# A change to a kernel

A Trainium2 kernel in raw Bass. Each change is traced through the code before it is run; then its result is given, and at the end why.

## The inputs

From the reference program:

~~~python
kernel_name = 'mk_flamingo_gated_d4_seqx_r4_6a131f'
~~~

The reference program's inputs, by name, type and shape:

~~~text
x: float32 [16, 256, 256]
ctx_1024: float32 [16, 256, 256]
mask_BxS2_bk1: bool [16, 256]
g_xattn: float32 [4]
g_ffn: float32 [4]
L0_xattn_Wq: float32 [256, 256]
L0_xattn_Wk: float32 [256, 256]
L0_xattn_Wv: float32 [256, 256]
L0_xattn_Wo: float32 [256, 256]
L0_xattn_lambda_q1: float32 [8]
L0_xattn_lambda_k1: float32 [8]
L0_xattn_lambda_q2: float32 [8]
L0_xattn_lambda_k2: float32 [8]
L0_xattn_subln_w: float32 [16]
L0_ffn_cn_w1: float32 [256, 256]
L0_ffn_cn_b1: float32 [256]
L0_ffn_cn_w2: float32 [256, 128]
L0_ffn_cn_b2: float32 [128]
L0_ffn_cn_w3: float32 [128, 64]
L0_ffn_cn_b3: float32 [64]
L0_ffn_cn_w4: float32 [64, 1]
L0_ffn_cn_b4: float32 [1]
L0_ffn_gc_w1: float32 [256, 128]
L0_ffn_gc_b1: float32 [128]
L0_ffn_gc_w2: float32 [128, 64]
L0_ffn_gc_b2: float32 [64]
L0_ffn_gc_w3: float32 [64, 1]
L0_ffn_gc_b3: float32 [1]
L0_ffn_adaptive_range: float32 [1]
L1_xattn_Wq: float32 [256, 512]
L1_xattn_Wkv: float32 [256, 1024]
L1_xattn_Wo: float32 [512, 256]
L1_xattn_ln_x_g: float32 [256]
L1_xattn_ln_x_b: float32 [256]
L1_xattn_ln_l_g: float32 [256]
L1_xattn_ln_l_b: float32 [256]
L1_xattn_ln_o_g: float32 [256]
L1_xattn_ln_o_b: float32 [256]
L1_ffn_router_w: float32 [256, 8]
L1_ffn_router_b: float32 [8]
L1_ffn_routed_w1: float32 [8, 256, 128]
L1_ffn_routed_w3: float32 [8, 256, 128]
L1_ffn_routed_w2: float32 [8, 128, 256]
L1_ffn_shared_w1: float32 [2, 256, 128]
L1_ffn_shared_w3: float32 [2, 256, 128]
L1_ffn_shared_w2: float32 [2, 128, 256]
L2_xattn_Wq: float32 [256, 256]
L2_xattn_bq: float32 [256]
L2_xattn_Wk: float32 [256, 256]
L2_xattn_bk: float32 [256]
L2_xattn_Wv: float32 [256, 256]
L2_xattn_bv: float32 [256]
L2_xattn_Wo: float32 [256, 256]
L2_xattn_bo: float32 [256]
L2_ffn_q_w: float32 [256, 256]
L2_ffn_q_b: float32 [256]
L2_ffn_k_w: float32 [256, 128]
L2_ffn_k_b: float32 [128]
L2_ffn_v_w: float32 [256, 128]
L2_ffn_v_b: float32 [128]
L2_ffn_o_w: float32 [256, 256]
L2_ffn_o_b: float32 [256]
L2_ffn_router_w: float32 [256, 8]
L2_ffn_router_b: float32 [8]
L2_ffn_w1: float32 [8, 256, 512]
L2_ffn_b1: float32 [8, 512]
L2_ffn_w2: float32 [8, 512, 256]
L2_ffn_b2: float32 [8, 256]
L3_xattn_Wq: float32 [256, 256]
L3_xattn_bq: float32 [256]
L3_xattn_Wk: float32 [256, 256]
L3_xattn_bk: float32 [256]
L3_xattn_Wv: float32 [256, 256]
L3_xattn_bv: float32 [256]
L3_ffn_w1: float32 [1024, 256]
L3_ffn_b1: float32 [1024]
L3_ffn_w2: float32 [256, 1024]
L3_ffn_b2: float32 [256]
~~~

## The kernel

This version passes the check below. Parts that the changes do not touch are left out, as marked.

~~~python
from contextlib import ExitStack
import numpy as np
import concourse.bass as bass
from concourse import mybir
P = 128
BATCH, T, D = 16, 256, 256
SLOTS = 2
PASSES = BATCH // SLOTS
TT = T // P
FC = D // P
EPS = 1e-5
LAMBDA_INIT = 0.8 - 0.6 * float(np.exp(-0.3 * 12))
L1_HEADS, L1_DIM = 8, 64
L1_KEYS = 2 * T
KT = L1_KEYS // P
MOE1, MOE1_ROUTED, MOE1_COLS = 10, 8, 2 * 128 + 2 * 128 + 256
MOE2, MOE2_COLS = 8, 2 * 512 + 4 * 256
STREAM_COLS = 2 * MOE2_COLS
RING1, RING2 = STREAM_COLS // MOE1_COLS, 2
EXPS = 2
RSQRT_MAGIC = float(0x5F3759DF)
MASKED = 3.0e38
# ... lines 23 to 32 left out
U8 = mybir.dt.uint8
RESIDENT = [
    ("l0_wq", 512), ("l0_wk", 512), ("l0_wv", 512), ("l0_wo", 512),
# ... lines 36 to 42 stand in the diff
    ("l2_bo", 256), ("ones8", 1), ("ones16", 1),
# ... lines 44 to 52 stand in the diff
    def __init__(self, name, heads, dim, v_of, group):
        self.name, self.heads, self.dim, self.v_of = name, heads, dim, v_of
        self.rows = group
# ... lines 56 to 70 left out
L1 = HeadPlan("l1", L1_HEADS, L1_DIM, lambda h: h, 0)
# ... lines 72 to 75 left out
SIGNALS = {
    "s_ctxT": ("ctxT",), "s_xt": ("l0.ln", "f0.ln", "l1.cln", "l1.ln", "f1.ln", "l2.ln", "f2.ln", "l3.ln", "f3.ln"), "s_ms": ("l0.norm",),
    "s_xb": ("l2.bias",), "s_vinit": ("l0.init", "l1.init", "l2.init", "f2.init", "l3.init"),
    "s_xnT": ("l0.xT", "f0.xT", "f1.xT", "l2.xT", "f2.xT", "l3.xT", "f3.xT"),
# ... lines 80 to 82 left out
    "s_mT": ("l1.shift", "l3.shift"), "s_P": ("l0.exp", "l1.exp", "l2.exp", "f2.exp"), "s_P3": ("l3.exp",),
    "s_pv": ("l0.pv", "l1.pv", "l2.pv", "f2.pv"), "s_back": ("l0.back", "l1.back", "l2.back", "f2.back"),
    "s_o": ("l0.norm",), "s_aT": ("l0.oT", "l1.oT", "l2.oT", "f2.oT"),
# ... lines 86 to 92 stand in the diff
}
READ = {
    "ctxT": "s_ctxT", **{n: "s_xnT" for n in SIGNALS["s_xnT"]}, **{n: "s_lo" for n in SIGNALS["s_lo"]},
# ... lines 96 to 98 left out
    **{n: "s_aT" for n in SIGNALS["s_aT"]}, **{n: "s_xadd" for n in SIGNALS["s_xadd"]}, "f0.g1": "s_g", "f0.g2": "s_g", "f0.g3": "s_g",
    "f0.h1": "s_hid", "f0.h2": "s_hid", "f0.h3": "s_hid", "f0.t": "s_tht", "f0.cT": "s_cT", "l1.cT": "s_kvT", "l1.xT": "s_kvT",
# ... lines 101 to 104 left out
def steps_of(s, *names):
    return [(n.split(":")[0], s, int(n.split(":")[1]) if ":" in n else 0) for n in names]
def scores(plan, s):
    n = plan.name
    return [(n + ".max", s, u) for u in range(plan.units)] + [(n + ".shift", s, c) for c in range(plan.shifts)]
def values(plan, s):
    n, steps, backs = plan.name, [], 0
    for u in range(plan.units + 1):
        if u < plan.units:
            steps.append((n + ".exp", s, u))
        if u:
            steps.append((n + ".pv", s, u - 1))
        if u > 1 and (u - 1) // plan.units_per_item // 4 > backs:
            steps.append((n + ".back", s, backs))
            backs += 1
    return steps + [(n + ".back", s, k) for k in range(backs, plan.backs)]
def experts(n, s, count):
    return [(f"{n}.{what}", s, e) for e in range(count) for what in ("up", "down")]
def slot_steps(s):
    cycles = [(f"f0.{n}", s, c) for c in (1, 2) for n in ("cT", "h1", "h2", "h3", "t", "turn")]
    return (
# ... lines 126 to 132 stand in the diff
                   "f2.q", "f2.qs:0", "f2.qs:1") + scores(F2, s) + values(F2, s)
        + steps_of(s, "l3.init", "f2.oT", "f2.mla", "f2.xs", "f2.lg", "f2.gate", "f2.cTr", "f2.b2") + experts("f2", s, MOE2)
        + steps_of(s, "l3.ln", "l3.xT", "l3.q", "l3.max", "l3.shift", "l3.exp", "l3.pv", "f3.ln", "f3.xT", "f3.h:0", "f3.h:1",
                   "f3.out"))
def context_steps(s):
    lists = [
        steps_of(s, "l0.init", "ctxT", "l0.k", "l0.v", "l0.ks:0", "l0.ks:1"),
        steps_of(s, "l1.cln", "l1.cT", "l1.kc", "l1.vc"),
# ... lines 141 to 160 left out
COUNT = {sem: numbered(steps_named(*names)) for sem, names in SIGNALS.items()}
# ... lines 162 to 166 left out
BEFORE = {"l1": L0, "l2": L1, "f2": L2, "l3": F2}
def build(nc, x_in, ctx_in, mask_in, resident_in, stage_in, moe1_in, moe2_in, out):
    with ExitStack() as ctx:
        def sb(name, shape, dt=F32):
            return ctx.enter_context(nc.sbuf_tensor(name, shape, dt))
        def sem(name):
# ... lines 173 to 179 stand in the diff
            return W_[name].rearrange("p (k n) -> p k n", k=k)
        sel8q, sel8k, sel16q, sel16k = (sb(n, [P, 2, P], F32R) for n in ("sel8q", "sel8k", "sel16q", "sel16k"))
        sel1 = sb("sel1", [P, L1_HEADS, P], BF16)
        sel3 = sb("sel3b", [P, P], BF16)
        w2q = sb("w2q", [P, 8, D], FP8)
        tg = sb("tg", [P, 8])
        nlam = sb("nlam", [P, 4])
# ... lines 187 to 197 stand in the diff
        tmp = sb("tmp", [P, 512])
        stats = sb("stats", [P, TT, 6])
        mv = sb("mv", [P, TT, 2])
        ve = sb("ve", [P, 32])
        rs = sb("rs", [P, 32])
        nt = sb("nt", [P, 32])
        rc = sb("rc", [P, 32])
# ... lines 205 to 227 stand in the diff
            ob.append(sb(f"ob{s}", [P, 1024]))
            ob_hi.append(over(f"ob_hi{s}", [P, 4, T]))
            oth.append(sb(f"oth{s}", [P, 4, T]))
            oth_lo.append(over(f"oth_lo{s}", [P, 4, T]))
        mx = per_slot("mx", [P, TT, 32])
        mT = per_slot("mT", [P, T], BF16)
        gate = per_slot("gate", [P, TT, 8])
        rms = per_slot("rms", [P, 32])
# ... lines 236 to 241 left out
        s_res = sem("s_res")
        s_raw = [sem("s_raw0"), sem("s_raw1")]
        s_split_hi = sem("s_split_hi")
        s_split_lo = sem("s_split_lo")
        s_kept = [sem("s_kept0"), sem("s_kept1")]
        s_stage = sem("s_stage")
        s_setup = sem("s_setup")
        s_setup_act = sem("s_setup_act")
# ... lines 250 to 256 stand in the diff
            return S[name], COUNT[name][step, s, u]
        def full(eng, step, s, u=0):
            eng.wait_ge(S["s_wfull"], UNIT[step, s, u])
            return wbank[(UNIT[step, s, u] - 1) % 3]
        def by_heads(plan, s):
            return va[s][:, 0:1024].rearrange("p (k h d) -> p k h d", k=TT, h=16)
        def by_heads1(s):
            return va[s][:, :].rearrange("p (k h d) -> p k h d", k=KT, h=L1_HEADS)
        def tokens(buf, chunks=FC):
            return buf[:, 0:TT * chunks * P].rearrange("p (t c) -> p t c", t=TT)
        def spread_views(plan, buf, w, j):
            c = plan.shifts
# ... lines 269 to 274 stand in the diff
                    w[:, 512:768].rearrange("p (k n) -> p k n", k=1))
        def expert2(e):
            cols = slice(e % RING2 * MOE2_COLS, (e % RING2 + 1) * MOE2_COLS)
            return ksp[e % RING2][:, :, :].rearrange("p a t -> p (a t)"), stream_lo[:, cols]
        def split_buffers(e):
            i = e % 2
            return (va[i][:, 0:MOE2_COLS], ksp[i][:, :, :].rearrange("p a t -> p (a t)"), qsp[i][:, :, :].rearrange("p a t -> p (a t)"))
# ... lines 282 to 288 left out
        def _(pe):
# ... lines 290 to 296 left out
            def filled(mm):
                mm.then_inc(S["s_wfull"], 1)
# ... lines 299 to 319 left out
            def spread_attention(plan, what, s, u):
                st = plan.name
                if what in ("k", "q"):
# ... lines 323 to 325 left out
                    else:
                        pe.wait_ge(*after("s_xnT", st + ".xT", s))
# ... lines 328 to 360 left out
                elif what == "exp":
# ... lines 362 to 364 left out
                    for kt in range(TT):
                        for a in range(2):
                            c, b = plan.place(2 * u + a)
                            mm = pe.matmul(w[:, a * 512 + kt * T:a * 512 + (kt + 1) * T],
                                           ksp[s][b:b + plan.rows, c, kt * P:(kt + 1) * P],
                                           qsp[s][b:b + plan.rows, c, :], start=True, stop=True)
                    filled(mm)
# ... lines 372 to 377 stand in the diff
                        pe.wait_ge(*after("s_xt", "l1.ln", s))
                    filled(transpose_features(w, qz[s][:, 0:2, :] if what == "cT" else xt[s]))
                elif what == "q":
                    pe.wait_ge(*after("s_kvT", "l1.xT", s))
# ... lines 382 to 389 stand in the diff
                    wv = mat("l1_wkv", FC)[:, :, 512:1024]
                    o = 0 if what == "vc" else T
                    filled(by_tokens(w, kvT[s][:, :, o:o + T], wv, 512, FC))
                elif what == "max":
                    w = take("l1.max", s, u)
                    if u == 0:
                        pe.wait_ge(*after("s_qz", "l1.q", s))
# ... lines 397 to 405 stand in the diff
                    pe.wait_ge(*after("s_mp", "l1.shift", s))
                    filled(transpose_tokens(w, 1, lambda tt, j: mp1[:, tt, :]))
                elif what == "exp":
                    w = take("l1.exp", s, u)
                    if u == 0:
# ... lines 411 to 419 stand in the diff
                st = plan.name
                n = COUNT["s_P"][st + ".exp", s, u] - 1
                i = ITEM[st + ".pv", s, u - u % plan.units_per_item] - 1
                if plan.item_starts(u) and i >= 2:
                    pe.wait_ge(S["s_oT"], i - 1)
                if u == 0:
                    if plan is L1:
                        pe.wait_ge(*after("s_v1", "l1.vc", s))
                    pe.wait_ge(*(after("s_v1", "l1.vl", s) if plan is L1 else after("s_v", st + ".v", s)))
# ... lines 429 to 466 left out
            def ffn_0(what, s, c):
                w = take("f0." + what, s, c)
                if what == "g1":
                    pe.wait_ge(*after("s_gm", "f0.mean", s))
# ... lines 471 to 473 left out
                elif what == "g2":
                    pe.wait_ge(*after("s_g", "f0.g1", s))
                    mm = pe.matmul(w[0:64, 0:1], W_["gc_w2"], gsm[s][:, 2:3], start=True, stop=True)
                elif what == "g3":
                    pe.wait_ge(*after("s_gw", "f0.g3", s))
                    mm = pe.matmul(w[:, 0:1], qz[s][0:64, 4, 0:P], W_["gc_w3"][0:64, :], start=True, stop=True)
                elif what == "cT":
                    pe.wait_ge(*after("s_cur", "f0.turn", s, c - 1))
                    mm = transpose_features(w, tokens(ob[s]) if c == 1 else xt[s])
                elif what == "h1":
                    pe.wait_ge(*(after("s_cT", "f0.cT", s, c) if c else after("s_xnT", "f0.xT", s)))
                    mm = by_features(w, mat("cn_w1", FC), xnT[s], 0, 2)
                elif what == "h2":
                    pe.wait_ge(*after("s_hid", "f0.h1", s, c))
                    mm = by_features(w, mat("cn_w2", FC), oth[s], 0, 1)
                elif what == "h3":
                    pe.wait_ge(*after("s_hid", "f0.h2", s, c))
                    mm = pe.matmul(w[0:64, 0:T], W_["cn_w3"], oth[s][:, 2, :], start=True, stop=True)
                elif what == "t":
                    pe.wait_ge(*after("s_hid", "f0.h3", s, c))
# ... lines 494 to 497 left out
            def ffn_1(what, s, e):
                w1, w3, w2 = expert1(e)
                w = take("f1." + what, s, e)
                if what == "lg":
                    pe.wait_ge(*after("s_xnT", "f1.xT", s))
# ... lines 503 to 510 left out
            def ffn_2(what, s, e):
# ... lines 512 to 529 left out
                elif what == "up":
                    pe.wait_ge(S[f"s_moe2_{e % RING2}"], 32 * (e // RING2 + 1))
# ... lines 532 to 548 left out
            def layer_3(what, s):
# ... lines 550 to 554 left out
                elif what == "q":
                    pe.wait_ge(*after("s_xnT", "l3.xT", s))
# ... lines 557 to 564 left out
                elif what == "exp":
                    pe.wait_ge(*after("s_mT", "l3.shift", s))
                    for kt in range(TT):
                        o = w[:, kt * T:(kt + 1) * T]
                        for k in range(FC):
                            pe.matmul(o, qz[s][:, 2 + k, kt * P:(kt + 1) * P], qz[s][:, k, :], start=(k == 0), stop=False)
# ... lines 571 to 574 left out
                    v3 = va[s][:, 0:TT * (D + 1)].rearrange("p (k n) -> p k n", k=TT)
                    mm = by_tokens(w, oth[s][:, 0:2, :], v3, D + 1, TT, stride=512)
                filled(mm)
# ... lines 578 to 583 stand in the diff
                    pe.wait_ge(*after("s_hq", "f3.h", s, 1))
                    hq = ob[s][:, 0:512].bitcast(FP8).rearrange("p (m t) -> p m t", m=8)
                    filled(by_tokens(w, hq, w2q, D, 8))
            pe.wait_ge(s_res, 16)
            pe.wait_ge(s_setup, 1)
            with pe.Fori(0, PASSES) as it:
                for step, s, u in SCHEDULE:
# ... lines 591 to 597 left out
                    elif what == "xT" and stage != "l1":
                        w = take(step, s)
                        pe.wait_ge(*after("s_xt", stage + ".ln", s))
# ... lines 601 to 623 left out
        def _(act):
            act.wait_ge(s_res, 16)
# ... lines 626 to 629 left out
            for e in range(MOE2):
                raw, hi, _ = split_buffers(e)
# ... lines 632 to 634 left out
                act.activation(hi, raw, ACT.Copy).then_inc(s_split_hi, 1)
            for n in range(2):
                act.wait_ge(s_kept[n], 32 * (MOE2 // 2))
            act.wait_ge(s_setup, 3)
            def evac(out_ap, in_ap, sig):
                act.activation(out_ap, in_ap, ACT.Copy).then_inc(S[sig], 1)
            def chunks_of(w, n=FC):
                return w[:, 0:n * T].rearrange("p (c t) -> p c t", c=n)
# ... lines 643 to 672 left out
            def exps(plan, s, u):
# ... lines 674 to 677 left out
                scale = {"l0": 8 ** -0.5, "l1": 1.0 / L1_DIM, "l2": 0.25, "f2": 8 ** -0.5}[plan.name]
                act.activation(pt[:, n % EXPS, :], w[:, :], ACT.Exp, scale=scale).then_inc(S["s_P"], 1)
# ... lines 680 to 687 left out
            with act.Fori(0, PASSES) as it:
                for step, s, u in SCHEDULE:
# ... lines 690 to 711 left out
                    elif step == "f0.g3":
                        act.wait_ge(*after("s_g", "f0.g2", s))
                        act.activation(qz[s][0:64, 4, 0:P], onesf[0:64, :], ACT.Copy, scale=gsm[s][0:64, 3:4]).then_inc(S["s_gw"], 1)
                        w = full(act, step, s)
                        act.activation(gsm[s][:, 4:5], w[:, 0:1], ACT.Tanh, scale=0.5, bias=halfb[:, 1:2]).then_inc(S["s_g"], 1)
# ... lines 717 to 729 left out
                    elif step in ("l1.cT", "l1.xT"):
                        o, g, b = (0, "lnx_g", "lnx_b") if what == "cT" else (T, "lnl_g", "lnl_b")
                        w = full(act, step, s)
                        if what == "cT":
                            full(act, "l0.out", s)
                        for c in range(FC):
                            h = act.activation(kvT[s][:, c, o:o + T], w[:, c * T:(c + 1) * T], ACT.Identity,
                                               scale=W_[g][:, c:c + 1], bias=W_[b][:, c:c + 1])
# ... lines 738 to 749 stand in the diff
                        o = 0 if what == "vc" else TT
                        evac(by_heads1(s)[:, o:o + TT, :, 0:L1_DIM], w[:, :].rearrange("p (k h d) -> p k h d", k=TT, h=L1_HEADS), "s_v1")
                    elif step == "f1.gate":
                        act.wait_ge(*after("s_top", "f1.lg", s))
                        act.activation(gsm[s][:, 4:6], gsm[s][:, 2:4], ACT.Tanh, scale=0.5).then_inc(S["s_act"], 1)
# ... lines 755 to 767 left out
                    elif step in ("l3.q", "l3.k"):
                        o = 0 if what == "q" else 2
                        biased(qz[s][:, o:o + 2, :], full(act, step, s), W_["l3_b" + what], FC).then_inc(S["s_qk3"], 1)
# ... lines 771 to 779 left out
        def _(dve):
            chain = [0]
            def link(ins):
                chain[0] += 1
                ins.then_inc(S["s_dve"], 1)
                dve.wait_ge(S["s_dve"], chain[0])
# ... lines 786 to 802 left out
            def normalise(dst, src, twice=False):
# ... lines 804 to 807 left out
                if twice:
                    once = rc[:, 0:TT]
# ... lines 810 to 824 left out
            def spread_attention(plan, what, s, u):
# ... lines 826 to 851 left out
                elif what == "shift":
                    if u == 0:
# ... lines 854 to 861 left out
                        dve.tensor_tensor(g[:, :, :, aug + 1], hb, m, ALU.subtract).then_inc(S["s_mp"], 1)
                    w = full(dve, st + ".shift", s, u)
                    q = qsp[s][:, 4 * u:4 * u + 4, :]
                    dve.tensor_tensor(q, q.bitcast(F32), w[:, :].rearrange("p (c t) -> p c t", t=T), ALU.add).then_inc(S["s_qaug"], 1)
            def turn_maxima(step, s, heads, at):
# ... lines 867 to 869 left out
                dve.tensor_tensor(mp1[:, :, at + heads:at + 2 * heads], hb, m, ALU.subtract).then_inc(S["s_mp"], 1)
                w = full(dve, step, s)
                dve.tensor_copy(mT[s][:, :], w[:, 0:T]).then_inc(S["s_mT"], 1)
            def back(plan, s, k):
# ... lines 874 to 886 left out
                if plan is L0:
                    odd = rc[:, 0:32].rearrange("p (n two) -> p n two", two=2)[:, :, 1]
# ... lines 889 to 905 left out
            def turn0(s, cyc):
# ... lines 907 to 910 left out
                if cyc == 0:
                    dve.wait_ge(*after("s_g", "f0.g3", s))
                    link(dve.tensor_scalar(g[:, 5:6], g[:, 4:5], 0.7, None, ALU.mult))
                else:
                    dve.wait_ge(*after("s_cur", "f0.turn", s, cyc - 1))
                dve.wait_ge(*after("s_tht", "f0.t", s, cyc))
# ... lines 917 to 946 left out
            def gate1(s):
                g = gsm[s]
                at = g[:, 60:64]
# ... lines 950 to 960 left out
            def gate2(s):
                g = gsm[s]
                at, ex = g[:, 60:64], g[:, 16:32].rearrange("p (t n) -> p t n", t=TT)
                second = g[:, 32:48].rearrange("p (t n) -> p t n", t=TT)
# ... lines 965 to 971 left out
                link(dve.tensor_tensor(gate[s][:, :, :], gate[s][:, :, :], second, ALU.add))
                link(dve.tensor_tensor(gate[s][:, :, :], gate[s][:, :, :], ex, ALU.mult))
                link(dve.tensor_reduce(g[:, 4:6], gate[s][:, :, :], AX_X, ALU.add))
                link(dve.tensor_scalar(g[:, 4:6], g[:, 4:6], 1e-8, None, ALU.add))
                link(dve.reciprocal(g[:, 6:8], g[:, 4:6]))
                link(dve.tensor_scalar(g[:, 6:8], g[:, 6:8], tg[:, 6:7], 0.3, ALU.mult, ALU.mult))
                signal(dve.tensor_tensor(gate[s][:, :, :], gate[s][:, :, :], g[:, 6:8].unsqueeze(2).to_broadcast([P, TT, 8]), ALU.mult),
# ... lines 979 to 985 stand in the diff
            setup_chain = sem("s_setup_dve")
            count = [0]
            def once(ins):
                count[0] += 1
                ins.then_inc(setup_chain, 1)
                dve.wait_ge(setup_chain, count[0])
            lam = W_["lam"].rearrange("p (n d) -> p n d", n=4)
# ... lines 993 to 998 stand in the diff
            once(dve.tensor_copy(sel3[:, :], W_["sel3"]))
            once(dve.tensor_copy(b2h, W_["f3_b2"]))
            once(dve.tensor_copy(b2q, b2h))
            dve.wait_ge(s_stage, 16)
            sg = stream
            for j, t in enumerate((sel8q, sel8k, sel16q, sel16k)):
                once(dve.tensor_copy(t[:, :, :], sg[:, 256 * j:256 * j + 256].rearrange("p (a b) -> p a b", a=2)))
            once(dve.tensor_copy(sel1[:, :, :], sg[:, 1024:2048].rearrange("p (a b) -> p a b", a=8)))
# ... lines 1007 to 1015 left out
            dve.tensor_scalar(nlam[:, 0:1], nlam[:, 0:1], LAMBDA_INIT, None, ALU.subtract).then_inc(s_setup, 1)
            dve.wait_ge(s_setup, 3)
            for e in range(MOE2):
# ... lines 1019 to 1022 left out
                dve.tensor_tensor(lo, raw, hi.bitcast(F32), ALU.subtract).then_inc(s_split_lo, 1)
            with dve.Fori(0, PASSES) as it:
                for step, s, u in SCHEDULE:
                    stage, what = step.split(".") if "." in step else (step, "")
# ... lines 1027 to 1033 stand in the diff
                    elif what == "back":
                        back(PLANS[stage], s, u)
                    elif step == "l0.norm":
# ... lines 1037 to 1039 left out
                        link(dve.tensor_reduce(ve[:, :], y, AX_X, ALU.add))
                        link(dve.tensor_scalar(ve[:, :], ve[:, :], 1.0 / 16, EPS, ALU.mult, ALU.add))
# ... lines 1042 to 1045 left out
                    elif step == "f0.mean":
                        dve.wait_ge(*after("s_xnT", "f0.xT", s))
                        link(dve.tensor_reduce(gsm[s][:, 0:2], xnT[s][:, :, :], AX_X, ALU.add))
                        dve.tensor_scalar(gsm[s][:, 0:2], gsm[s][:, 0:2], 1.0 / T, None, ALU.mult).then_inc(S["s_gm"], 1)
                    elif step == "f0.turn":
                        turn0(s, u)
                    elif step == "f0.add":
                        dve.wait_ge(*after("s_cur", "f0.turn", s, 2))
                        link(dve.scalar_tensor_tensor(x[s][:, :, :], tokens(ob[s]), tg[:, 4:5], x[s][:, :, :], ALU.mult, ALU.add))
                    elif step == "l1.cln":
# ... lines 1056 to 1061 stand in the diff
                           .then_inc(S["s_mx"], 1)
                    elif step == "l1.shift":
                        dve.wait_ge(*after("s_mx", "l1.max", s, L1.units - 1))
                        turn_maxima(step, s, L1_HEADS, 0)
                    elif step == "l1.out":
                        out1(s)
                    elif step == "f1.lg":
                        g = gsm[s]
                        top = top_two(step, s, g[:, 16:32].rearrange("p (t n) -> p t n", t=TT), "r1_b")
                        dve.tensor_tensor(g[:, 2:4], top[:, :, 0], top[:, :, 1], ALU.subtract).then_inc(S["s_top"], 1)
# ... lines 1072 to 1085 left out
                    elif step == "f2.lg":
                        lg = gsm[s][:, 0:16].rearrange("p (t n) -> p t n", t=TT)
                        top = top_two(step, s, lg, "r2_b")
                        dve.tensor_tensor(lg, lg, top[:, :, 0:1].to_broadcast([P, TT, 8]), ALU.subtract).then_inc(S["s_top"], 1)
# ... lines 1090 to 1100 left out
                    elif step == "f2.up":
                        dve.wait_ge(*after("s_gelu2", step, s, u))
                        link(dve.tensor_copy(ob_hi[s][:, :, :], oth[s][:, :, :]))
                        dve.tensor_tensor(oth_lo[s][:, :, :], oth[s][:, :, :], ob_hi[s][:, :, :].bitcast(F32), ALU.subtract).then_inc(S["s_up2"], 1)
                    elif step == "f2.down":
                        add_to_x(step, s, u, lambda tt: gate[s][:, tt, u:u + 1])
                    elif step == "l3.v":
# ... lines 1108 to 1110 left out
                        dve.tensor_tensor(v3[:, :, 0:D], w[:, 0:512].rearrange("p (t c) -> p t c", t=TT),
                                          W_["l3_bv"].unsqueeze(1).to_broadcast([P, TT, D]), ALU.add).then_inc(S["s_v3"], 1)
# ... lines 1113 to 1132 left out
        def _(pool):
            chain = [0]
            def link(ins):
                chain[0] += 1
                ins.then_inc(S["s_pool"], 1)
                pool.wait_ge(S["s_pool"], chain[0])
# ... lines 1139 to 1152 left out
            pool.wait_ge(s_split_lo, MOE2)
            with pool.Fori(0, PASSES) as it:
                for step, s, u in SCHEDULE:
# ... lines 1156 to 1163 left out
                    elif step == "l2.bias":
                        pool.wait_ge(*after("s_xt", "l2.ln", s))
                        pool.tensor_tensor(x[s][:, :, :], x[s][:, :, :], l2bo.unsqueeze(1).to_broadcast([P, TT, D]), ALU.add)\
                            .then_inc(S["s_xb"], 1)
# ... lines 1168 to 1174 stand in the diff
                    hi, lo = split_buffers(e)[1:]
                    sp.wait_ge(s_split_lo, e - 1)
                    sp.dma_start(split[e - 2, 0], hi.bitcast(F32)).then_inc(s_kept[e % 2], 16)
                    sp.dma_start(split[e - 2, 1], lo.bitcast(F32)).then_inc(s_kept[e % 2], 16)
                sp.dma_start(split_buffers(e)[0], moe2_in[e]).then_inc(s_raw[e % 2], 16)
            for e in (MOE2 - 2, MOE2 - 1):
                hi, lo = split_buffers(e)[1:]
                sp.wait_ge(s_split_lo, e + 1)
                sp.dma_start(split[e, 0], hi.bitcast(F32)).then_inc(s_kept[e % 2], 16)
                sp.dma_start(split[e, 1], lo.bitcast(F32)).then_inc(s_kept[e % 2], 16)
            for n in range(2):
                sp.wait_ge(s_kept[n], 32 * (MOE2 // 2))
            sp.wait_ge(s_res, 16)
            sp.wait_ge(s_setup, 1)
            sp.sem_inc(s_out, 16 * SLOTS)
            with sp.Fori(0, PASSES) as it:
                def element(ap, s):
                    return ap[bass.ds(it * SLOTS + s, 1)]
                def used(step, e):
                    full(sp, step, 0, e)
# ... lines 1195 to 1200 stand in the diff
                    sp.dma_start(x[s][:, :, :], element(x_in, s).rearrange("o (t p) c -> p (o t) c", p=P)).then_inc(s_x[s], 16)
                    sp.dma_start(mrow[s][:, :], element(mask_in, s)).then_inc(s_x[s], 16)
                for e in range(MOE1):
# ... lines 1204 to 1209 stand in the diff
                    if e >= RING2:
                        used("f2.down", e - RING2)
                    else:
                        used("f1.down", max(f for f in range(MOE1) if f % RING1 * MOE1_COLS < (n + 1) * MOE2_COLS
                                            and (f % RING1 + 1) * MOE1_COLS > n * MOE2_COLS))
                    hi, lo = expert2(e)
                    sp.dma_start(lo.bitcast(F32), split[e, 1]).then_inc(S[f"s_moe2_{n}"], 16)
# ... lines 1217 to 1222 stand in the diff
                sp.wait_ge(s_pass_end, 4)
                for q in (*S.values(), s_pass_end):
                    sp.sem_clear(q)
                sp.sem_inc(s_go, 1)
            sp.wait_ge(s_out, 16 * SLOTS)
def _columns(w):
    k = w.shape[0] // P
# ... lines 1230 to 1245 left out
def _resident(a):
    f2q = a["L2_ffn_q_w"].reshape(D, 16, 16)[:, :, 0:8].reshape(D, P)
    f2qb = a["L2_ffn_q_b"].reshape(16, 16)[:, 0:8].reshape(P)
    half = np.zeros((P, 2), np.float32)
# ... lines 1250 to 1290 left out
    for rows, dim in ((32, 8), (64, 16)):
# ... lines 1292 to 1302 left out
def kernel(**inputs):
# ... lines 1304 to 1313 left out
    for name, v in arrays.items():
        v = np.ascontiguousarray(v)
        feed[f"in_{name}_dram"] = v
        args.append(nc.dram_tensor(f"in_{name}_dram", v.shape, _mybir.dt.from_np(v.dtype), kind="ExternalInput").ap())
    args.append(nc.dram_tensor("out_0_dram", (BATCH, T, D), F32, kind="ExternalOutput").ap())
# ... lines 1319 to 1321 left out
~~~

## The check

Each version is built for the chip and then run in the instruction-level simulator with its race detector on. The run must end, and the outputs must be finite and agree with the reference within bounds. A version can fail by a data race, a semaphore race, a deadlock, NaN or inf, wrong values, a read of memory that it has not written, or a refusal by the build. The simulator fills memory that was never written with NaN and refuses most reads of bytes that still belong to an earlier tile. The race detector takes semaphore waits and drains, with what follows from them, as order. Queue order serves between TensorE's matmuls and transposes, except in the row-tile case below; on another engine it does not order a compute instruction's write after an earlier compute instruction's read, whatever the distance. It also counts as data races, when nothing orders them, two engines on one PSUM bank and 32-partition quadrant, reads included; two matmuls from different row tiles of one tiling mode into one bank and quadrant; and two Pool instructions in which different Q7 cores both read or both write the same 16 partitions, the cores being counted from each operand's start partition. A wait on an engine's compute instruction covers its earlier compute instructions. Most reads of SBUF or PSUM bytes last written under another tensor's name are refused, padding included.

## Change 1, to the kernel above

~~~diff
--- before.py
+++ after.py
@@ -36,7 +36,7 @@
     ("ident", 128), ("g_x", 4), ("g_f", 4), ("lam", 32), ("subln", 16),
     ("cn_w1", 512), ("cn_w2", 256), ("cn_w3", 64), ("cn_w4", 1), ("gc_w1", 256), ("gc_w2", 64), ("gc_w3", 1),
     ("cn_b1", 2), ("cn_b2", 1), ("cn_b3", 1), ("cn_b4", 1), ("gc_b1", 1), ("gc_b2", 1), ("gc_b3", 1), ("range", 1),
-    ("l1_wq", 1024), ("l1_wkv", 2048), ("l1_wo", 1024), ("lnx_g", 2), ("lnx_b", 2), ("lnl_g", 2), ("lnl_b", 2),
+    ("lnx_g", 2), ("lnx_b", 2), ("lnl_g", 2), ("lnl_b", 2),
     ("lno_g", 256), ("lno_b", 256), ("half", 2), ("sel3", 128),
     ("r1_w", 16), ("r1_b", 8), ("iota8", 8),
     ("l2_wq", 512), ("l2_wk", 512), ("l2_wv", 512), ("l2_wo", 512), ("l2_bq", 2), ("l2_bk", 2), ("l2_bv", 256),
@@ -44,9 +44,13 @@
     ("f2_q", 256), ("f2_k", 256), ("f2_v", 256), ("f2_o", 256), ("f2_qb", 1), ("f2_kb", 1), ("f2_vb", 128),
     ("f2_ob", 2), ("r2_w", 16), ("r2_b", 8), ("f2_b1", 32), ("f2_b2", 256),
     ("l3_wq", 512), ("l3_wk", 512), ("l3_wv", 512), ("l3_bq", 2), ("l3_bk", 2), ("l3_bv", 256),
-    ("f3_w1", 2048), ("f3_b1", 8), ("f3_b2", 256),
+    ("f3_b1", 8), ("f3_b2", 256),
 ]
+LATE = [("l1_wkv", 2048), ("l1_wq", 1024), ("l1_wo", 1024)]
+LAST = [("f3_w1", 2048)]
 RESIDENT_COLS = sum(n for _, n in RESIDENT)
+LATE_COLS = sum(n for _, n in LATE)
+RESIDENT = RESIDENT + LATE + LAST
 STAGE = [("sel8q", 256), ("sel8k", 256), ("sel16q", 256), ("sel16k", 256), ("sel1", 1024), ("f3_w2", 2048)]
 STAGE_COLS = sum(n for _, n in STAGE)
 class HeadPlan:
@@ -86,7 +90,7 @@
     "s_xadd": ("l0.out", "l1.out", "f1.down", "l2.out", "f2.down", "f2.b2", "l3.pv", "f3.out"),
     "s_gm": ("f0.mean",), "s_gw": ("f0.g3",), "s_g": ("f0.g1", "f0.g2", "f0.g3"), "s_hid": ("f0.h1", "f0.h2", "f0.h3"),
     "s_tht": ("f0.t",), "s_cur": ("f0.turn",), "s_cT": ("f0.cT",),
-    "s_kvT": ("l1.cT", "l1.xT"), "s_qz": ("l1.q",), "s_k1": ("l1.kc", "l1.kl"), "s_v1": ("l1.vc", "l1.vl"),
+    "s_kvT": ("l1.cT", "l1.xT"), "s_qhi": ("l1.q",), "s_k1hi": ("l1.kc", "l1.kl"), "s_qz": ("l1.q",), "s_k1": ("l1.kc", "l1.kl"), "s_v1": ("l1.vc", "l1.vl"),
     "s_lg": ("f1.lg", "f2.lg"), "s_top": ("f1.lg", "f2.lg"), "s_act": ("f1.gate", "f2.gate"), "s_silu": ("f1.up",),
     "s_up1": ("f1.up",), "s_gelu2": ("f2.up",), "s_up2": ("f2.up",), "s_xs": ("f2.xs",), "s_gt": ("f2.gate",), "s_cTr": ("f2.cTr",), "s_mla": ("f2.mla",),
     "s_qk3": ("l3.k", "l3.q"), "s_v3": ("l3.v",), "s_hq": ("f3.h",), "s_xfin": ("f3.out",),
@@ -126,7 +130,7 @@
         steps_of(s, "l0.ln", "l0.xT", "l0.q", "l0.qs:0", "l0.qs:1") + scores(L0, s) + values(L0, s)
         + steps_of(s, "l1.init", "l0.norm", "l0.oT", "l0.out", "f0.ln", "f0.xT", "f0.mean", "f0.h1:0", "f0.g1", "f0.h2:0", "f0.g2",
                    "f0.h3:0", "f0.g3", "f0.t:0", "f0.turn:0") + cycles
-        + steps_of(s, "f0.add", "l1.ln", "l1.xT", "l1.q", "l1.kl", "l1.vl") + scores(L1, s) + values(L1, s)
+        + steps_of(s, "f0.add", "l1.ln", "l1.xT", "l1.kl", "l1.vl", "l1.q") + scores(L1, s) + values(L1, s)
         + steps_of(s, "l2.init", "l1.oT", "l1.out", "f1.ln", "f1.xT", "f1.lg", "f1.gate") + experts("f1", s, MOE1)
         + steps_of(s, "l2.ln", "l2.xT", "l2.bias", "l2.q", "l2.qs:0", "l2.qs:1") + scores(L2, s) + values(L2, s)
         + steps_of(s, "f2.init", "l2.oT", "l2.out", "f2.ln", "f2.xT", "f2.hs", "f2.k", "f2.v", "f2.ks:0", "f2.ks:1",
@@ -173,7 +177,7 @@
             return ctx.enter_context(nc.semaphore(name))
         res = sb("res", [P, RESIDENT_COLS])
         at, W_ = 0, {}
-        for name, n in RESIDENT:
+        for name, n in RESIDENT[:-len(LATE + LAST)]:
             W_[name] = res[:, at:at + n]
             at += n
         def mat(name, k):
@@ -187,11 +191,17 @@
         subw = sb("subw", [P, 16])
         halfb = sb("halfb", [P, 2])
         onesf = sb("onesf", [P, P])
-        ones_row = sb("ones_row", [1, T], BF16)
+        first_row = sb("first_row", [P, T], BF16)
         def over(name, shape):
             return nc.alloc_sbuf_tensor_at(name, shape, F32R, offset=nc.sbuf_base - int(np.prod(shape[1:])) * 4)
         stream = sb("stream", [P, STREAM_COLS])
         stream_lo = over("stream_lo", [P, STREAM_COLS])
+        W_["f3_w1"] = stream[:, 0:2048]
+        late, at = {}, 0
+        for name, n in LATE:
+            W_[name] = stream[:, at:at + n]
+            late[name] = (at, at + n)
+            at += n
         pt = sb("pt", [P, EXPS, 1024])
         mp = sb("mp", [P, TT, 1024])
         mp1 = sb("mp1", [P, TT, P])
@@ -205,23 +215,24 @@
         hib = sb("hib", [P, TT, 32], BF16)
         def per_slot(name, shape, dt=F32):
             return [sb(f"{name}{s}", shape, dt) for s in range(SLOTS)]
-        def shared(name, shape, dt, name2, shape2):
+        def shared(name, shape, dt, name2, shape2, dt2=F32):
             first, second = [], []
             for s in range(SLOTS):
                 first.append(sb(f"{name}{s}", shape, dt))
                 n = int(np.prod(shape[1:])) * 4
-                second.append(nc.alloc_sbuf_tensor_at(f"{name2}{s}", shape2, F32, offset=nc.sbuf_base - n))
+                second.append(nc.alloc_sbuf_tensor_at(f"{name2}{s}", shape2, dt2, offset=nc.sbuf_base - n))
             return first, second
         x = per_slot("x", [P, TT, D])
         cx = per_slot("cx", [P, TT, D])
         mrow = per_slot("mrow", [1, T], U8)
-        maskb = per_slot("maskb", [1, T], BF16)
+        maskb = per_slot("maskb", [P, T], BF16)
         ctxT = per_slot("ctxT", [P, FC, T])
         xnT = per_slot("xnT", [P, FC, T])
         xt = per_slot("xt", [P, TT, D])
         hl, kvT = shared("hl", [P, 2, 512], F32R, "kvT", [P, 2, 512])
         qsp, qz = shared("qsp", [P, 8, T], F32R, "qz", [P, L1_HEADS, T])
-        ksp, k1 = shared("ksp", [P, 8, T], F32R, "k1", [P, 4, L1_KEYS])
+        k1, ksp = shared("k1", [P, L1_HEADS, L1_KEYS], F32R, "ksp", [P, 8, T], F32R)
+        qodd = per_slot("qodd", [P, 4, T], F32R)
         va = per_slot("va", [P, KT * L1_HEADS * (L1_DIM + 1)])
         ob, ob_hi, oth, oth_lo = [], [], [], []
         for s in range(SLOTS):
@@ -250,7 +261,7 @@
         s_pass_end = sem("s_pass_end")
         s_go = sem("s_go")
         s_out = sem("s_out")
-        S = {n: sem(n) for n in (*COUNT, "s_wfull", "s_dve", "s_pool", "s_x0", "s_x1", "s_cx0", "s_cx1",
+        S = {n: sem(n) for n in (*COUNT, "s_l1w", "s_f3w", "s_wfull", "s_dve", "s_pool", "s_x0", "s_x1", "s_cx0", "s_cx1",
                                  *(f"s_moe1_{n}" for n in range(RING1)), *(f"s_moe2_{n}" for n in range(RING2)))}
         s_x, s_cx = [S["s_x0"], S["s_x1"]], [S["s_cx0"], S["s_cx1"]]
         def after(name, step, s, u=0):
@@ -269,6 +280,14 @@
             to = buf[:, 0:4 * c, :].rearrange("p (c j b) t -> p c j b t", c=c, j=2)[:, :, j]
             frm = w[:, :].rearrange("p (b c t) -> p c b t", b=2, c=2)[:, 0:c]
             return to, frm
+        def q_low(s, h):
+            if h % 2 == 0:
+                return hl[s][:, :, :].rearrange("p a b -> p (a b)").rearrange("p (c t) -> p c t", t=T)[:, h // 2, :]
+            return qodd[s][:, h // 2, :]
+        def q_lows(s, odd):
+            if odd:
+                return qodd[s][:, :, :]
+            return hl[s][:, :, :].rearrange("p a b -> p (a b)").rearrange("p (c t) -> p c t", t=T)
         def expert1(e):
             w = stream[:, e % RING1 * MOE1_COLS:(e % RING1 + 1) * MOE1_COLS]
             return (w[:, 0:256].rearrange("p (k n) -> p k n", k=FC), w[:, 256:512].rearrange("p (k n) -> p k n", k=FC),
@@ -372,6 +391,7 @@
             def attention1(what, s, u):
                 if what in ("cT", "xT"):
                     w = take("l1." + what, s)
+                    pe.wait_ge(S["s_l1w"], 16)
                     if what == "cT":
                         pe.wait_ge(*after("s_xt", "l1.cln", s))
                     else:
@@ -382,8 +402,7 @@
                     filled(by_features(take("l1.q", s), mat("l1_wq", FC), kvT[s][:, :, T:2 * T], 0, 4))
                 elif what in ("kc", "kl"):
                     o = 0 if what == "kc" else T
-                    if what == "kc":
-                        pe.wait_ge(*after("s_kvT", "l1.cT", s))
+                    pe.wait_ge(*after("s_kvT", "l1.cT" if what == "kc" else "l1.xT", s))
                     filled(by_features(take("l1." + what, s), mat("l1_wkv", FC), kvT[s][:, :, o:o + T], 0, 4))
                 elif what in ("vc", "vl"):
                     w = take("l1." + what, s)
@@ -397,9 +416,10 @@
                         pe.wait_ge(*after("s_k1", "l1.kc", s))
                         pe.wait_ge(*after("s_k1", "l1.kl", s))
                     for tt in range(TT):
-                        pe.matmul(w[:, tt * 512:(tt + 1) * 512], qz[s][:, u, tt * P:(tt + 1) * P],
-                                  k1[s][:, u // 2, :], start=True, stop=False)
-                        mm = pe.matmul(w[:, tt * 512:tt * 512 + T], ones_row[:, 0:P], maskb[s][:, :], start=False, stop=True)
+                        for n, q in enumerate((qsp[s][:, u, :], q_low(s, u))):
+                            pe.matmul(w[:, tt * 512:(tt + 1) * 512], q[:, tt * P:(tt + 1) * P], k1[s][:, u, :],
+                                      start=(n == 0), stop=False)
+                        mm = pe.matmul(w[:, tt * 512:tt * 512 + T], first_row[:, 0:P], maskb[s][:, :], start=False, stop=True)
                     filled(mm)
                 elif what == "shift":
                     w = take("l1.shift", s)
@@ -411,9 +431,10 @@
                         pe.wait_ge(*after("s_mT", "l1.shift", s))
                     for kt in range(KT):
                         o = w[:, kt * T:(kt + 1) * T]
-                        pe.matmul(o, k1[s][:, u // 2, kt * P:(kt + 1) * P], qz[s][:, u, :], start=True, stop=False)
+                        for n, q in enumerate((qsp[s][:, u, :], q_low(s, u))):
+                            pe.matmul(o, k1[s][:, u, kt * P:(kt + 1) * P], q, start=(n == 0), stop=False)
                         if kt < TT:
-                            pe.matmul(o, maskb[s][:, kt * P:(kt + 1) * P], ones_row[:, :], start=False, stop=False)
+                            pe.matmul(o, maskb[s][:, kt * P:(kt + 1) * P], first_row[:, :], start=False, stop=False)
                         mm = pe.matmul(o, sel1[:, u, :], mT[s][:, :], start=False, stop=True)
                     filled(mm)
             def values_by_exps(plan, s, u):
@@ -578,6 +599,7 @@
             def ffn_3(what, s, c):
                 w = take("f3." + what, s, c)
                 if what == "h":
+                    pe.wait_ge(S["s_f3w"], 16)
                     pe.wait_ge(*after("s_xnT", "f3.xT", s))
                     filled(by_features(w, mat("f3_w1", FC), xnT[s], 4 * c, 4))
                 else:
@@ -738,12 +760,18 @@
                         h.then_inc(S["s_kvT"], 1)
                     elif step == "l1.q":
                         w = full(act, step, s)
-                        for half in range(2):
-                            h = act.activation(qz[s][:, half::2, :], chunks_of(w, 4), ACT.Copy, scale=W_["half"][:, half:half + 1])
-                        h.then_inc(S["s_qz"], 1)
+                        for odd in range(2):
+                            for rows in range(2):
+                                h = act.activation(qsp[s][64 * rows:64 * rows + 64, odd::2, :],
+                                                   chunks_of(w, 4)[64 * odd:64 * odd + 64], ACT.Copy)
+                        h.then_inc(S["s_qhi"], 1)
                     elif step in ("l1.kc", "l1.kl"):
                         o = 0 if what == "kc" else T
-                        evac(k1[s][:, :, o:o + T], chunks_of(full(act, step, s), 4), "s_k1")
+                        w = full(act, step, s)
+                        for odd in range(2):
+                            r = slice(64 * odd, 64 * odd + 64)
+                            h = act.activation(k1[s][r, odd::2, o:o + T], chunks_of(w, 4)[r], ACT.Copy)
+                        h.then_inc(S["s_k1hi"], 1)
                     elif step in ("l1.vc", "l1.vl"):
                         w = full(act, step, s)
                         act.wait_ge(*after("s_vinit", "l1.init", s))
@@ -979,7 +1007,10 @@
                        "s_gt", "f2.gate", s)
             dve.wait_ge(s_res, 16)
             dve.memset(onesf[:, :], 1.0)
-            dve.memset(ones_row[:, :], 1.0)
+            dve.memset(first_row[:, :], 0.0)
+            for s in range(SLOTS):
+                dve.memset(maskb[s][:, :], 0.0)
+                dve.memset(qodd[s][:, :, :].bitcast(F32), 0.0)
             dve.memset(mp[:, :, :], 0.0)
             dve.memset(mp1[:, :, :], 0.0)
             dve.memset(nt[:, :], 0.0)
@@ -993,6 +1024,7 @@
             for j in range(2):
                 once(dve.tensor_tensor(tmp[:, 8 * j:8 * j + 8], lam[:, 2 * j, :], lam[:, 2 * j + 1, :], ALU.mult))
                 once(dve.tensor_reduce(nlam[:, j:j + 1], tmp[:, 8 * j:8 * j + 8], AX_X, ALU.add))
+            once(dve.memset(first_row[0:1, :], 1.0))
             once(dve.tensor_scalar(subw[:, :], W_["subln"], 1.0 - LAMBDA_INIT, None, ALU.mult))
             once(dve.tensor_scalar(halfb[:, 0:1], W_["cn_b4"], 0.5, None, ALU.mult))
             once(dve.tensor_scalar(halfb[:, 1:2], W_["gc_b3"], 0.5, None, ALU.mult))
@@ -1027,7 +1059,7 @@
                     if what == "ln":
                         if stage == "l0":
                             dve.wait_ge(s_x[s], 32)
-                            dve.tensor_scalar(maskb[s][:, :], mrow[s][:, :], 1.0, MASKED, ALU.subtract, ALU.mult)
+                            dve.tensor_scalar(maskb[s][0:1, :], mrow[s][:, :], 1.0, MASKED, ALU.subtract, ALU.mult)
                         signal(normalise(xt[s], x[s], stage == "l1"), "s_xt", step, s)
                     elif step in ("l2.v", "f2.v") or stage in ("l0", "l2", "f2") and what in ("k", "q", "max", "shift"):
                         spread_attention(PLANS[stage], what, s, u)
@@ -1056,6 +1088,23 @@
                         dve.wait_ge(s_cx[s], 16)
                         full(dve, "l0.exp", s, L0.units - 1)
                         signal(normalise(qz[s], cx[s]), "s_xt", step, s)
+                    elif step == "l1.q":
+                        w = full(dve, step, s)[:, :].rearrange("p (c t) -> p c t", t=T)
+                        full(dve, "l1.vc", s)
+                        dve.memset(q_lows(s, 0)[64:128].bitcast(F32), 0.0)
+                        dve.wait_ge(*after("s_qhi", step, s))
+                        for odd in range(2):
+                            r = slice(64 * odd, 64 * odd + 64)
+                            h = dve.tensor_tensor(q_lows(s, odd)[r], w[r], qsp[s][r, odd::2, :].bitcast(F32), ALU.subtract)
+                        h.then_inc(S["s_qz"], 1)
+                    elif step in ("l1.kc", "l1.kl"):
+                        o = 0 if what == "kc" else T
+                        w = full(dve, step, s)[:, :].rearrange("p (c t) -> p c t", t=T)
+                        dve.wait_ge(*after("s_k1hi", step, s))
+                        for odd in range(2):
+                            r, other = slice(64 * odd, 64 * odd + 64), slice(64 - 64 * odd, 128 - 64 * odd)
+                            h = dve.tensor_tensor(k1[s][other, odd::2, o:o + T], w[r], k1[s][r, odd::2, o:o + T].bitcast(F32), ALU.subtract)
+                        h.then_inc(S["s_k1"], 1)
                     elif step == "l1.max":
                         w = full(dve, step, s, u)
                         dve.tensor_reduce(mx[s][:, :, u], w[:, :].rearrange("p (t k) -> p t k", t=TT), AX_X, ALU.max)\
@@ -1168,7 +1217,7 @@
                 pass_end(pool, it)
         @block.sync
         def _(sp):
-            sp.dma_start(res[:, :], resident_in).then_inc(s_res, 16)
+            sp.dma_start(res[:, :], resident_in[:, 0:RESIDENT_COLS]).then_inc(s_res, 16)
             sp.dma_start(stream[:, :], stage_in).then_inc(s_stage, 16)
             for e in range(MOE2):
                 if e >= 2:
@@ -1195,6 +1244,7 @@
                     full(sp, step, 1, e)
                 for s in range(SLOTS):
                     sp.dma_start(cx[s][:, :, :], element(ctx_in, s).rearrange("o (t p) c -> p (o t) c", p=P)).then_inc(s_cx[s], 16)
+                sp.dma_start(stream[:, :], resident_in[:, RESIDENT_COLS:RESIDENT_COLS + LATE_COLS]).then_inc(S["s_l1w"], 16)
                 sp.wait_ge(s_out, 16 * SLOTS)
                 sp.sem_clear(s_out)
                 for s in range(SLOTS):
@@ -1204,6 +1254,11 @@
                     n = e % RING1
                     if e >= RING1:
                         used("f1.down", e - RING1)
+                    else:
+                        for name, steps in (("l1_wkv", ("l1.kc", "l1.vc", "l1.kl", "l1.vl")), ("l1_wq", ("l1.q",)), ("l1_wo", ("l1.out",))):
+                            if n * MOE1_COLS < late[name][1] and (n + 1) * MOE1_COLS > late[name][0]:
+                                for step in steps:
+                                    used(step, 0)
                     sp.dma_start(stream[:, n * MOE1_COLS:(n + 1) * MOE1_COLS], moe1_in[e]).then_inc(S[f"s_moe1_{n}"], 16)
                 for e in range(MOE2):
                     n = e % RING2
@@ -1217,6 +1272,10 @@
                     if e < RING2:
                         full(sp, "f2.exp", e, F2.units - 1)
                     sp.dma_start(hi.bitcast(F32), split[e, 0]).then_inc(S[f"s_moe2_{n}"], 16)
+                for e in range(MOE2 - RING2, MOE2):
+                    if e % RING2 == 0:
+                        used("f2.down", e)
+                sp.dma_start(stream[:, 0:2048], resident_in[:, RESIDENT_COLS + LATE_COLS:]).then_inc(S["s_f3w"], 16)
                 for s in range(SLOTS):
                     sp.wait_ge(*after("s_xfin", "f3.out", s))
                     sp.dma_start(element(out, s).rearrange("o (t p) c -> p (o t) c", p=P), x[s][:, :, :]).then_inc(s_out, 16)
~~~

### Trace

1. Inventory, in diff order.
- `RESIDENT` loses `l1_wq`, `l1_wkv`, `l1_wo` and `f3_w1`. `LATE` and `LAST` are appended again after `RESIDENT_COLS` is computed.
- `SIGNALS` gains `s_qhi` and `s_k1hi`.
- The slot order becomes `l1.kl, l1.vl, l1.q`.
- The `W_` loop stops before the last four names, and `first_row` replaces `ones_row`.
- The late weights become views of `stream`.
- `maskb` grows to 128 partitions. `k1` becomes the owner of `ksp`'s bytes with eight heads, and `qodd` is new.
- `s_l1w` and `s_f3w` join `S`, and `q_low`/`q_lows` are added.
- PE gets new waits, high/low score products and 128-row mask products.
- ACT writes the high parts and DVE the low parts; DVE setup gains memsets.
- SP loads `res` from part of `resident_in`, loads late weights each pass, guards the first expert loads and loads `f3_w1` at the end.

2. Does SBUF still fit? `res` shrinks by 2048+1024+1024+2048 = 6144 words, 24576 bytes. `k1` holds 8·512 words where the pair held 2048: +8192 bytes per slot, 16384 in all. `qodd` adds 4096 bytes per slot, 8192 in all. The sum is 24576. `first_row` and `maskb` take per-partition bytes that their one-row forms already reserved. The total is unchanged.

3. Do the stream views line up? `STREAM_COLS` = 4096. `l1_wkv` is 0..2048, `l1_wq` 2048..3072, `l1_wo` 3072..4096. SP copies `RESIDENT_COLS:RESIDENT_COLS + LATE_COLS`, the same order and width, and `f3_w1` takes the 2048 columns after them. The packing body of `_resident` is left out; its name list has the matching order.

4. Is the first late load ordered after the staging reads? SP first waits `s_kept[n]` for 32·4. Those copies follow `s_split_lo`, and DVE splits only after `dve.wait_ge(s_setup, 3)`. All three setup increments therefore precede the load. On later passes `s_pass_end` at 4 separates it from the last `f3.h` reads.

5. Do expert loads overwrite late weights too soon? Each is 768 columns. For e=0 and 1 only `l1_wkv` overlaps, so SP waits `l1.kc, l1.vc, l1.kl, l1.vl` of both slots. For e=2, 1536..2304, `l1_wkv` and `l1_wq` match. For e=3, 2304..3072, only `l1_wq` matches, because `(n + 1) * MOE1_COLS > 3072` is false. For e=4, 3072..3840, `l1_wo` matches. Columns 3840..4096 are next written by the second expert of layer 2, after an `f1.down`. PE waited `s_l1w` before these products, so the two DMA writes are ordered too.

6. Can those waits close a cycle? Slot 0's `f1.up:4` needs slot 1's `l1.out` earlier on PE. The merge code is left out, but the old ring wait already needs slot 1's `f1.down:0` before slot 0's `f1.up:5`. Slot 1's `l1.out` is six steps before that down step, while slot 0's `up:4` is only two before `up:5`. A steady lag that satisfies the old wait satisfies this one. For e=0 the needed `l1.vl` lies far earlier still.

7. The end load waits `used("f2.down", 6)`, as only even experts' low parts occupy columns 0..2048. Slot 0's `f3.h` comes twelve steps after its own `f2.down:6`, and the old two-deep ring forces a shorter slot lag. PE waits `s_f3w` at 16, and the semaphore is cleared after every engine ended its pass.

8. Is the head algebra right? ACT copies `chunks_of(w, 4)[64*odd:64*odd+64]` to both row halves of `qsp[:, odd::2]`, shape [64,4,256] on each side. For even heads `k1` has high in rows 0..63 and low, through `other`, in 64..127. For odd heads these swap: `other` = slice(0,64). `qsp` times `k1` gives qhi·khi + qhi·klo. The low q sits in `r`, the rows of khi, and is zero elsewhere: `hl[64:128]` by the memset in the step, `qodd[0:64]` by the setup memset. Only qlo·klo is dropped. The values of `half` are left out; the old use picks one half of the rows per parity.

9. Are the bytes of `hl` free for low q? They alias `kvT`. PE order is now `kl, vl, q`, and DVE waits `full(l1.q)` and `full(l1.vc)`, so every projection from `kvT` is finished. ACT's `kvT` writes precede those products through `s_kvT`. PE later reads these bytes as `hl`, last written as `hl`. Layer 2's `hl` write follows a PE product later than `l1.exp`.

10. `k1` over `ksp`: with n = 4096·4 bytes, `ksp` begins at `k1`'s start. ACT's first write waits for `l1.kc`, which comes after `l1.cT`, which waits for `l1.cln`; that step waited for the last `l0.exp`. Layer 2 later rewrites `ksp` under its own name. `qsp` is written after PE consumed `qz` in `cT` and `g3`.

11. PSUM sharing: both engines read `w`. DVE waits `s_qhi` or `s_k1hi` before its first PSUM read, and `s_qz`/`s_k1` rise only on its last instruction. The lines of `READ` for these steps are left out; had they the old names, a bank is freed only after both readers. DVE handles both steps at their schedule positions and waits only on that or earlier work, so no cycle appears.

12. Operand legality: each new DVE subtraction has one PSUM and one SBUF input, so the two-SBUF-quadrant hang in the Trainium skill's "VectorE: DVE Perf Modes" does not apply. The outputs are F32R for F32R products. The zero memsets go through an F32 bitcast, and zero needs no rounding. Each score output is 512 fp32 columns, one bank, opened by one `start`.

13. Mask: row 0 of `first_row` is 1 and its other rows are 0; `maskb` rows 1..127 are 0. The row-0 memset follows waited `once` instructions, which cover the clearing memset. Masked entries stay at the bf16 form of -3e38, finite, and 0·0 elsewhere adds nothing. Each pass rewrites only row 0.

14. Weighing: no printed line shows a fault. The riskiest new access is the DVE write of low q over `kvT`; `full(dve, step, s)` with `l1.q` moved behind `kl` and `vl` closes it. Some doubt remains over the unseen merge, `READ` and packing lines. The forecast is a pass.

Verdict before the run: it passes the check (chance of passing: 81 in 100).

### Result

The version passed the check. It also gave the right result on a Trainium2 chip.

## Why change 1 passed

A near version failed with a data race:

~~~text
RaceCondition: Single-core race (core 0)
WRITE(kvT0_50) without proper synchronization with prior op READ(kvT0_50) which is PE instruction #665, but this WRITE is only synchronized with PE instructions through #664.
Prior Instruction I-975 :  PE Matmult wait:S[s_v1]>=2 out=[dt.float32@w1_set:[[1024, 128], [1, 256]]] in=[dt.float32@kvT0_50_set+256:[[1024, 128], [1, 256]], dt.float32@stream_set:[[4096, 128], [1, 128]]] start_tensor_calc=True stop_tensor_calc=False tile_size=(128, 128) tile_position=(0, 0) 
[cut]
~~~

From that version to this one:

~~~diff
--- before.py
+++ after.py
@@ -403,6 +403,5 @@
                 elif what in ("kc", "kl"):
                     o = 0 if what == "kc" else T
-                    if what == "kc":
-                        pe.wait_ge(*after("s_kvT", "l1.cT", s))
+                    pe.wait_ge(*after("s_kvT", "l1.cT" if what == "kc" else "l1.xT", s))
                     filled(by_features(take("l1." + what, s), mat("l1_wkv", FC), kvT[s][:, :, o:o + T], 0, 4))
                 elif what in ("vc", "vl"):
~~~

The easiest break is the read-after-write on the upper half of `kvT`. ACT writes columns `T` onward in `l1.xT`, and `kl`, `vl` and `q` all read them. In the schedule `"l1.kl", "l1.vl", "l1.q"` the first reader is `kl`, so the wait that `q` performs, `pe.wait_ge(*after("s_kvT", "l1.xT", s))`, comes too late to protect it.

The line `pe.wait_ge(*after("s_kvT", "l1.cT" if what == "kc" else "l1.xT", s))` holds `kl` until ACT has written that half. PE queue order then covers `vl` and `q`.

The near version waited only for `kc`. Its message names the reader: I-975, PE instruction #665, with inputs `kvT0_50_set+256` and `stream_set`. Offset 256 is `T`, and the stream operand at offset 0 is the start of `l1_wkv`, so this is the first product of `l1.kl` in slot 0. The writer is not named. It is likely ACT's `l1.xT` activation, which waits for the transposes, likely ending at #664, and for nothing at #665. The wait `S[s_v1]>=2` on the product does not cover that write.

The rule that semaphore waits give order between engines comes from the check's text. The architecture skill page agrees that engines run in parallel and synchronise only through semaphores. In the kernel before the change, `l1.q` stood before `l1.kl`, so its wait protected `kl`.

The trace in hindsight. Step 9 decided it: "ACT's `kvT` writes precede those products through `s_kvT`" is true. It does not quote the changed wait in `kl`, nor say that the reorder makes `kl` the first reader. Step 14 ranks the low-q write over `kvT` as riskiest; that write is ordered, but the near version broke at the `kl` read.

One sentence of step 12 is too broad: "Each score output is 512 fp32 columns, one bank, opened by one `start`" holds for `l1.max`, but in `l1.exp` each output `w[:, kt * T:(kt + 1) * T]` is 256 columns, so two groups, each with its own `start`, share a bank. That is harmless, because each group ends before the next one starts. The recount of step 2 gives 24576 bytes removed and 16384 + 8192 added.

Steps 3, 6, 7, 8 and 11 rested partly on left-out packing, merge, `half` or `READ` lines. The pass settles those doubts for the check, and the chip's right result supports the values there.

To carry over. When a reorder moves a step ahead of the one whose semaphore wait it relied on, find the new first reader of each buffer on that engine and check that it waits for the producer of exactly the half it reads.
